# MoE tail rework: extra blocks moved earlier, result rows for k=5 and k=4 fetched early, final sum split differently between PE and DVE, with matching changes to the rare-case fallback

A Trainium2 kernel in raw Bass, reviewed for correctness before it was run.

## The reference

~~~python
import numpy as np
import jax
import jax.numpy as jnp
def _softmax(x, axis=-1):
    return jax.nn.softmax(x, axis=axis)
def _gelu(x):
    return jax.nn.gelu(x, approximate=True)
def _silu(x):
    return jax.nn.silu(x)
def _sigmoid(x):
    return jax.nn.sigmoid(x)
def _layernorm(x, axis=-1, eps=1e-05):
    m = jnp.mean(x, axis=axis, keepdims=True)
    v = jnp.var(x, axis=axis, keepdims=True)
    return (x - m) / jnp.sqrt(v + eps)
def _scatter_add(tgt, idx, src, axis=0):
    return tgt.at[idx].add(src)
def _segment_sum(src, seg, n):
    return jax.ops.segment_sum(src, seg, n)
kernel_name = 'mk_sandwich_d1_jaxref_r8_67650f'
def setup_inputs(seed: int=0):
    np.random.seed(seed)
    _w = jnp.asarray
    def _L0_attn_setup():
        import jax, jax.numpy as jnp
        import numpy as np
        B, T, C = (4, 512, 256)
        key = jax.random.key(seed)
        k0, k1, k2, k3 = jax.random.split(key, 4)
        s = 0.02
        x = jax.random.normal(k0, (B, T, C), jnp.float32)
        W_act = jax.random.normal(k1, (C, 2 * C), jnp.float32) * s
        W_val = jax.random.normal(k2, (C, C), jnp.float32) * s
        W_rec = jax.random.normal(k3, (C, 2 * C), jnp.float32) * s
        return {'x': x, 'W_act': W_act, 'W_val': W_val, 'W_rec': W_rec}
    _L0_attn_in = _L0_attn_setup()
    def _L0_ffn_setup():
        import jax, jax.numpy as jnp
        import numpy as np
        B, S, H = (2, 64, 256)
        E, I, K = (64, 176, 6)
        NS = 2
        SH_I = I * NS
        key = jax.random.key(seed)
        ks = jax.random.split(key, 6)
        s = 0.02
        return {'hidden_states': jax.random.normal(ks[0], (B, S, H), jnp.float32), 'gate_w': jax.random.normal(ks[1], (E, H), jnp.float32) * s, 'experts_w1': jax.random.normal(ks[2], (E, I, H), jnp.float32) * s, 'experts_w2': jax.random.normal(ks[3], (E, H, I), jnp.float32) * s, 'shared_gate_up': jax.random.normal(ks[4], (2 * SH_I, H), jnp.float32) * s, 'shared_down': jax.random.normal(ks[5], (H, SH_I), jnp.float32) * s}
    _L0_ffn_in = _L0_ffn_setup()
    _d = {'L0_attn_x': _L0_attn_in['x'], 'L0_attn_W_act': _L0_attn_in['W_act'], 'L0_attn_W_val': _L0_attn_in['W_val'], 'L0_attn_W_rec': _L0_attn_in['W_rec'], 'L0_ffn_gate_w': _L0_ffn_in['gate_w'], 'L0_ffn_experts_w1': _L0_ffn_in['experts_w1'], 'L0_ffn_experts_w2': _L0_ffn_in['experts_w2'], 'L0_ffn_shared_gate_up': _L0_ffn_in['shared_gate_up'], 'L0_ffn_shared_down': _L0_ffn_in['shared_down']}
    _x0 = _d['L0_attn_x']
    _d['L0_attn_x'] = jax.random.normal(jax.random.fold_in(jax.random.key(seed), 1), (2, 512, 256), dtype=_x0.dtype)
    del _x0
    return _d
def reference(L0_attn_x, L0_attn_W_act, L0_attn_W_val, L0_attn_W_rec, L0_ffn_gate_w, L0_ffn_experts_w1, L0_ffn_experts_w2, L0_ffn_shared_gate_up, L0_ffn_shared_down):
    def _L0_attn_ref(x, W_act, W_val, W_rec):
        import jax, jax.numpy as jnp
        import numpy as np
        B, T, C = (4, 512, 256)
        Bx, Tx, Cx = x.shape
        shifted = jnp.concatenate([jnp.zeros_like(x[:, :1]), x[:, :-1]], axis=1)
        ct = jnp.concatenate([shifted, x], axis=-1)
        xv = jax.nn.sigmoid(jax.nn.relu(jnp.einsum('btk,ck->btc', ct, W_act)))
        z = xv.reshape(Bx, Tx, Cx // 2, 2)
        re, im = (z[..., 0], z[..., 1])
        mag = jnp.sqrt(re * re + im * im)
        m = jax.lax.cummax(mag, axis=1)
        re, im = (re / m, im / m)
        def cmul(a, b):
            ar, ai = a
            br, bi = b
            return (ar * br - ai * bi, ar * bi + ai * br)
        re_p, im_p = jax.lax.associative_scan(cmul, (re, im), axis=1)
        kv = jnp.stack([re_p, im_p], axis=-1).reshape(Bx, Tx, Cx)
        r = jax.nn.sigmoid(jax.nn.relu(jnp.einsum('btk,ck->btc', ct, W_rec)))
        return jnp.einsum('btk,ck->btc', kv, W_val) * r ** 4
    def _L0_ffn_ref(hidden_states, gate_w, experts_w1, experts_w2, shared_gate_up, shared_down):
        import jax, jax.numpy as jnp
        import numpy as np
        B, S, H = (2, 64, 256)
        E, I, K = (64, 176, 6)
        NS = 2
        SH_I = I * NS
        orig_shape = hidden_states.shape
        x = hidden_states.reshape(-1, orig_shape[-1])
        router_logits = x @ gate_w.T
        probs = jax.nn.softmax(router_logits, axis=-1)
        topk_w, topk_idx = jax.lax.top_k(probs, K)
        topk_w = topk_w / jnp.sum(topk_w, axis=-1, keepdims=True)
        combine = jnp.sum(jax.nn.one_hot(topk_idx, E, dtype=x.dtype) * topk_w[..., None], axis=1)
        h = jax.nn.silu(jnp.einsum('th,eih->tei', x, experts_w1))
        y = jnp.einsum('tei,ehi->teh', h, experts_w2)
        routed_out = jnp.einsum('teh,te->th', y, combine)
        gu = x @ shared_gate_up.T
        g, u = jnp.split(gu, 2, axis=-1)
        shared_out = jax.nn.silu(g) * u @ shared_down.T
        return (routed_out + shared_out).reshape(orig_shape)
    x = L0_attn_x
    x = x + _layernorm(_L0_attn_ref(_layernorm(x, axis=-1), L0_attn_W_act, L0_attn_W_val, L0_attn_W_rec), axis=-1)
    x = x + _layernorm(_L0_ffn_ref(_layernorm(x, axis=-1), L0_ffn_gate_w, L0_ffn_experts_w1, L0_ffn_experts_w2, L0_ffn_shared_gate_up, L0_ffn_shared_down), axis=-1)
    return x
_drawn_inputs = setup_inputs
def setup_inputs(seed=0):
    import zlib
    import numpy as np
    out = dict(_drawn_inputs(seed))
    spreads = {}
    factors = {}
    for name, (base, spread) in spreads.items():
        noise = np.random.default_rng([zlib.crc32(name.encode()), seed]).standard_normal(out[name].shape)
        drawn = base * np.exp(spread * noise) if base else spread * noise
        out[name] = jnp.asarray(drawn.astype(out[name].dtype))
    for name, factor in factors.items():
        out[name] = (out[name] * factor).astype(out[name].dtype)
    return out
~~~

## The kernel before

This version passed the check below.

Parts that the change does not touch are left out, as marked.

~~~python
from contextlib import ExitStack
import concourse.bass as bass
from concourse import mybir
F32 = mybir.dt.float32
BF16 = mybir.dt.bfloat16
I32 = mybir.dt.int32
U32 = mybir.dt.uint32
U16 = mybir.dt.uint16
ALU = mybir.AluOpType
ACT = mybir.ActivationFunctionType
AX = mybir.AxisListType
P = 128
EPS = 1e-5
TOPK = 6
EXTRA = 2
RING = 8
SPAN = 1024
def moe_block(nc, x, w_act, w_rec, w_val, gate, pairs, w12, w2b, sgu, sd_a, sd_b, out):
    NTOK, C = x.shape
    NT = NTOK // P
    B = 2
    T = NTOK // B
    TB = T // P
    KC = C // P
    E = gate.shape[2]
    I = (w12.shape[2] - C) // KC
    IR = I - P
    HALF = 64
    PK = 2 * P + HALF + IR
    PW2 = KC * PK
    PW = pairs.shape[2]
    IS = sgu.shape[2] // 2
    SC = [(0, P), (P, P), (2 * P, IS - 2 * P)]
    NB = E + EXTRA
    NP = NB // 2
    X0 = E - 8
    W = C + E // 2
    YTRASH = TOPK * NTOK
    assert EXTRA == 2 and X0 % 2 == 0
    assert NT == 8 and KC == 2 and B == 2 and E % 2 == 0 and 0 < IR <= HALF and len(SC) == 3
    assert NTOK <= SPAN and PW == PW2 + 3 * C
    x_slots = nc.dram_tensor("x_slots", [E * SPAN + 2 * EXTRA * P, W], F32).ap()
    y_rows = nc.dram_tensor("y_rows", [YTRASH + (8 + EXTRA) * P, C], F32).ap()
    with ExitStack() as ctx:
        def sb(name, shape, dt=F32):
            return ctx.enter_context(nc.sbuf_tensor(name, shape, dt))
        def sem(name):
            return ctx.enter_context(nc.semaphore(name))
        bank = [ctx.enter_context(nc.psum_tensor(f"bank{i}", [P, 512], F32)) for i in range(8)]
        ident = sb("ident", [P, P])
        tri = sb("tri", [P, P], BF16)
        ones = sb("ones", [P, P], BF16)
# ... lines 53 to 64 left out
        sda_sb = sb("sda_sb", [P, 2, C])
        sdb_sb = sb("sdb_sb", [SC[2][1], C])
        x_sb = sb("x_sb", [P, NT, C])
        work = sb("work", [P, NT, C])
        work2 = sb("work2", [P, NT, C])
        early = sb("early", [P, 8 * W])
        xnT = early[:, 0:KC * B * (T + 1)].rearrange("p (k b t) -> p k b t", k=KC, b=B)
        xg = early[:].rearrange("p (n w) -> p n w", n=8)
        zbuf = sb("zbuf", [P, 2 * B * T])
        rare = sb("rare", [P, 2, NT], BF16)
        rare_no = sb("rare_no", [P, 1])
        Z = zbuf[:].rearrange("p (m b t) -> p m b t", m=2, b=B)
        yS = zbuf[:].rearrange("p (n d) -> p n d", n=8)
        rows = sb("rows", [P, NT, W])
        w_all = sb("w_all", [P, 2 * RING, PW])
        w_flat = w_all[:].rearrange("p j w -> p (j w)")
        LOW = TOPK // 2
        ya = [w_flat[:, NT * C * n:NT * C * (n + 1)].rearrange("p (c d) -> p c d", c=NT) for n in range(TOPK)]
        yb = w_flat[:, 0:2 * NT * C].rearrange("p (k c d) -> p k c d", k=2, c=NT)
        def scan_part(n, k):
            at = RING * PW + B * T * n
            return w_flat[:, at:at + B * T].rearrange("p (k t) -> p k t", k=k)
        hidT = sb("hidT", [P, 3, NTOK])
        hid_flat = hidT[:].rearrange("p a t -> p (a t)")
        diag = hidT[:].rearrange("p a t -> p (a t)").rearrange("p (c k t) -> p c k t", c=NT, k=LOW)
        empty_rows = hidT[:].rearrange("p a t -> p (a t)")[:, 0:8 * W].rearrange("p (n w) -> p n w", n=8)
        r4 = sb("r4", [P, NT, C])
        r4_flat = r4[:].rearrange("p c d -> p (c d)")
        prob, cw = (r4_flat[:, NT * E * n:NT * E * (n + 1)].rearrange("p (c e) -> p c e", c=NT) for n in range(2))
        xz = r4_flat[:, 2 * NT * E:2 * NT * E + EXTRA * W].rearrange("p (n w) -> p n w", n=EXTRA)
        x2nT = sb("x2nT", [P, KC, NTOK])
        first = [scan_part(n, B) for n in range(2)]
        mag2 = (first[0][:, 0, :], x2nT[:, 0, T:2 * T])
        inv = (first[0][:, 1, :], x2nT[:, 1, T:2 * T])
        peak = (first[1][:, 0, :], hid_flat[:, 8 * W:8 * W + T])
# ... lines 100 to 227 left out
        o_y_ps = sem("o_y_ps")
        o_y = sem("o_y")
        def scattered(s):
            return 16 * (s // 8 + 1)
        UNIT = (range(0, TB), range(TB, TB + 2), range(TB + 2, NT))
        def is_extra(s):
            return X0 <= s < X0 + EXTRA
        def expert(s):
            return s if s < X0 else s - EXTRA
        def home(q):
            return q % (2 * RING)
        def loaded(q):
            return 16 * (1 + (q >= 2 * RING))
        SECOND = (*((k, c) for u in (1, 2) for k in range(2, TOPK)[::-1] for c in UNIT[u]),
                  *((k, c) for k in (1, 0) for c in range(TB, NT)))
        WITHOUT = (10, 6)
        def sends_for(e):
            if e < WITHOUT[1]:
                return 10 + 2 * min(e, 3)
            return 20 if e < WITHOUT[0] else 24
        def product_at(n):
            half = T // 2
            return ((0, T), (T, half), (T + half, half))[n // 3]
        def product_in(n, g):
            rows, width = SC[n % 3][1], product_at(n)[1]
# ... lines 253 to 259 left out
        QUADS = (6, 26)
        LATE = 4
        LOOP_AT = 7
        EXTRA_AT = 18
        in_loop = range(2 * RING, E // 2)
        assert LATE * PW >= 4 * B * T and 8 * W + T <= 3 * NTOK
        UP = (1, 2, 4, 8)
        assert T % (2 * UP[-1]) == 0
        def parts(scratch, n):
            return tuple(scratch[:, k, 0:2 * n].rearrange("p (m n) -> p m n", m=2) for k in range(2))
        def factors(b, first, end, dist, scratch):
            n = (end - 1 - first) // (2 * dist) + 1
            return (Z[:, :, b, first:end:2 * dist], Z[:, :, b, first - dist:end - dist:2 * dist],
                    parts(scratch, n))
        CUT = 13 * T // 16
        def in_work(c):
            return work[:, c, :]
        def in_x(c):
            return x_sb[:, c, :]
        def in_sum(c):
            return sum_b[c // 2][:, C * (c % 2):C * (c % 2) + C]
        def in_row(c):
# ... lines 282 to 284 left out
        def _(sp):
# ... lines 286 to 304 left out
            def load_rows(s):
                sp.dma_start(xg[:, s % 8, :], x_slots[SPAN * s:SPAN * s + P, :]).then_inc(xg_in[s % 8], 16)
            for q in (*range(RING), *range(RING + LATE, 2 * RING)):
                load_pair(q)
# ... lines 309 to 314 left out
            for p in range(3):
                sp.wait_ge(sent_first[p], 16 * TOPK * TB // 3)
            for s in range(8):
                rows_sent(s)
# ... lines 319 to 323 left out
            def extra_expert(n):
                return sp.value_load(ext_i[0:1, n:n + 1], min_val=0, max_val=E - 1)
            def extra_first(n, e):
                by_k = w12[bass.ds(e, 1)].rearrange("e p n -> p (e n)")[:, 0:KC * I].rearrange("p (k i) -> p k i", k=KC)
                to_k = wx[:, 0:PW2].rearrange("p (k i) -> p k i", k=KC)
                sp.dma_start(to_k[:, :, P * n:P * n + P], by_k[:, :, 0:P]).then_inc(w_ext[n], 16)
                sp.dma_start(to_k[:, :, 2 * P + HALF * n:2 * P + HALF * n + IR], by_k[:, :, P:I]).then_inc(w_ext[n], 16)
            def extra_second(n, e):
                one = w12[bass.ds(e, 1)].rearrange("e p n -> p (e n)")
                sp.dma_start(wx[:, PW2 + C * n:PW2 + C * n + C], one[:, KC * I:KC * I + C]).then_inc(w_ext[n], 16)
                sp.dma_start(wx[HALF * n:HALF * n + IR, PW2 + 2 * C:PW],
                             w2b[bass.ds(e, 1)].rearrange("e p n -> p (e n)")).then_inc(w_ext[n], 16)
            for s in range(E - 8):
                sp.wait_ge(token_done, s // 2 + 1)
                if s + 8 <= WITHOUT[0]:
                    rows_sent(s + 8)
                load_rows(s + 8)
                for n in range(EXTRA):
                    if s == EXTRA_AT + 8 * n:
                        extra_rows(n)
                    elif s == EXTRA_AT + 8 * n + 2:
                        e = extra_expert(n)
                        extra_first(n, e)
                    elif s == EXTRA_AT + 8 * n + 4:
                        extra_second(n, e)
                n = (s - LOOP_AT) // 3
                if s >= LOOP_AT and (s - LOOP_AT) % 3 == 0 and n < len(in_loop):
                    q = in_loop[n]
                    sp.wait_ge(y_ps, q - 2 * RING + 1)
                    load_pair(q)
            with sp.If(sp.value_load(ext_i[0:1, 2 * EXTRA:2 * EXTRA + 1], min_val=0, max_val=1)):
                sp.wait_ge(y_ps, NP)
                for s in range(NB - 8, NB):
                    sp.wait_ge(scat[s % 8], scattered(s))
                for k in range(TOPK):
                    sp.dma_start(yr[:, k], zeros[:].unsqueeze(1).to_broadcast([P, NT, C])).then_inc(y_zero, 16)
                sp.wait_ge(y_zero, 16 * TOPK)
                with sp.Fori(0, E) as e:
                    sp.wait_ge(o_y, e * NT + 1)
                    sp.dma_start(ow12, w12[bass.ds(e, 1)].rearrange("e p n -> p (e n)")).then_inc(o_ld, 16)
                    sp.dma_start(ow2b, w2b[bass.ds(e, 1)].rearrange("e p n -> p (e n)")).then_inc(o_ld, 16)
            for s in range(NB - TOPK - 8, NB - TOPK):
                sp.wait_ge(scat[s % 8], scattered(s))
            for k in range(TOPK)[::-1]:
                s = NB - 1 - k
                sp.wait_ge(scat[s % 8], scattered(s))
                if k >= 2:
                    sp.dma_start(ya[k], yr[:, k]).then_inc(ya_in[k], 16)
            for p in range(4):
                sp.dma_start(yb[:, :, 2 * p:2 * p + 2, :], yr[:, 0:2, 2 * p:2 * p + 2, :]).then_inc(yb_in[p], 16)
            outv = out.rearrange("(c p) d -> p c d", p=P)
            for k in range(4):
                sp.wait_ge(fin_dve, k + 1)
                sp.dma_start(outv[:, 2 * k:2 * k + 2, :], work[:, 2 * k:2 * k + 2, :]).then_inc(out_done, 16)
            sp.wait_ge(out_done, 64)
        @block.gpsimd
        def _(pool):
            pool.memset(ident[:], 0.0).then_inc(consts, 1)
            pool.wait_ge(consts, 1)
            pool.affine_select(out=ident[:], in_=ident[:], compare_op=ALU.not_equal, fill=1.0, base=0,
                               pattern=[[-1, P]], channel_multiplier=1).then_inc(consts, 1)
            pool.memset(half_one[:, 0:1], 0.5).then_inc(consts, 1)
            pool.memset(half_one[:, 1:2], 1.0).then_inc(consts, 1)
            pool.memset(zeros[:], 0.0).then_inc(consts, 1)
            pool.memset(ones[:], 1.0).then_inc(consts, 1)
            pool.wait_ge(consts, 6)
            pool.affine_select(out=tri[:], in_=ones[:], compare_op=ALU.is_gt, fill=0.0, base=0,
                               pattern=[[1, P]], channel_multiplier=-1).then_inc(consts, 1)
            pool.memset(xnT[:, :, :, 0:1], 0.0).then_inc(consts, 1)
            pool.iota(row_no[:], [[0, 1]], base=0, channel_multiplier=1,
                      allow_small_or_imprecise_dtypes=True).then_inc(consts, 1)
            pool.memset(empty_rows, 0.0).then_inc(consts, 1)
            pool.wait_ge(consts, 10)
            pool.iota(empty_rows[:, :, C:W].bitcast(U16), [[P, 8], [0, E]], base=YTRASH, channel_multiplier=1
                      ).then_inc(consts, 1)
            pool.iota(spare_no[:], [[P, EXTRA]], base=E * SPAN, channel_multiplier=0,
                      allow_small_or_imprecise_dtypes=True).then_inc(consts, 1)
            pool.iota(turn_no[:, 0:TB], [[TOPK * NTOK + 1, TB]], base=TOPK * NTOK, channel_multiplier=NT,
                      allow_small_or_imprecise_dtypes=True).then_inc(consts, 1)
            pool.iota(turn_no[:, TB:NT], [[2, 2], [TOPK * NTOK + 1, 2]], base=TOPK * NTOK + TB, channel_multiplier=NT,
                      allow_small_or_imprecise_dtypes=True).then_inc(consts, 1)
            pool.memset(below[:, :, E:E + 2], 2e38).then_inc(consts, 1)
            pool.iota(expert8[:], [[0, TB], [SPAN // P, E]], base=0, channel_multiplier=0,
                      allow_small_or_imprecise_dtypes=True).then_inc(consts, 1)
            pool.iota(ext_no[:], [[1, EXTRA], [0, E]], base=0, channel_multiplier=0,
                      allow_small_or_imprecise_dtypes=True).then_inc(consts, 1)
            pool.iota(ext_e[:], [[0, EXTRA], [1, E]], base=0, channel_multiplier=0,
                      allow_small_or_imprecise_dtypes=True).then_inc(consts, 1)
            steps = [0]
            def mark(ins):
                steps[0] += 1
                ins.then_inc(pool_chain, 1)
            def link(ins):
                mark(ins)
                pool.wait_ge(pool_chain, steps[0])
            def scale(b, t0):
                m, v = mag2[b][:, t0:], inv[b][:, t0:]
                pool.wait_ge(inv_act, b + 1)
# ... lines 422 to 427 left out
                link(pool.tensor_tensor(Z[:, :, b, t0:], Z[:, :, b, t0:],
                                        inv[b][:, t0:].unsqueeze(1).to_broadcast([P, 2, T - t0]), ALU.mult))
            def level(b, first, dist):
                hi, lo, (pr, pi) = factors(b, first, T, dist, prod_pool)
                n = hi.shape[2]
# ... lines 433 to 447 left out
            for n in range(TOPK * TB):
                if n >= 3:
                    pool.wait_ge(sent_first[n % 3], 16 * (n // 3))
                send(TOPK - 1 - n // TB, n % TB).then_inc(sent_first[n % 3], 16)
            pool.wait_ge(slot_done, 2)
            for n, (k, c) in enumerate(SECOND):
# ... lines 454 to 458 left out
            for s in range(NB):
                if s == 4:
# ... lines 461 to 466 left out
                    for n in range(EXTRA):
                        pool.indirect_dma_start(x_slots, bass.IndirectOffsetOnAxis(
                            ap=ext_r[:, n:n + 1], axis=0), xz[:, n, :], None).then_inc(ext_fill, 16)
                pool.wait_ge(y_done, s + 1)
                pool.wait_ge(token_done, s // 2 + 1)
                pool.indirect_dma_start(y_rows, bass.IndirectOffsetOnAxis(ap=token_i[:, s % 32:s % 32 + 1].bitcast(U32), axis=0),
                                        yS[:, s % 8, :], None).then_inc(scat[s % 8], 16)
        @block.scalar
        def _(act):
            def first_rsqrt(q, c0, n=TB):
                act.wait_ge(var_done, q + 1)
                act.activation(rs0[:, c0:c0 + n], ve[:, c0:c0 + n], ACT.Abs_reciprocal_sqrt).then_inc(rs_act, 1)
            def normalise(q, dst, src, c0, first=2, n=TB):
                act.wait_ge(rstd_done, q + 1)
                act.wait_ge(shift_done, q + 1)
                for c in range(c0 + first, c0 + n):
                    act.activation(dst(c), src(c), ACT.Identity, bias=shift[:, c:c + 1],
                                   scale=rstd[:, c:c + 1]).then_inc(norm_act, 1)
            def gate_z(b):
                for m in range(2):
                    n = 2 * b + m
                    act.wait_ge(z_ps, n + 1)
                    act.activation(Z[:, m, b, :], bank[4 + n][:], ACT.Tanh, scale=0.5).then_inc(z_th, 1)
                    act.wait_ge(z_th, n + 1)
                    act.activation(Z[:, m, b, :], Z[:, m, b, :], ACT.Relu).then_inc(z_relu, 1)
# ... lines 492 to 496 left out
            def gate_r(k):
                rk = r4[:, 2 * k:2 * k + 2, :]
                act.wait_ge(r_ps, k + 1)
                act.activation(rk, bank[k][:].rearrange("p (c d) -> p c d", c=2), ACT.Tanh, scale=0.5).then_inc(r_th, 1)
                act.wait_ge(r_th, k + 1)
                act.activation(rk, rk, ACT.Relu).then_inc(r_relu, 1)
                act.wait_ge(r_relu, k + 1)
                act.activation(rk, rk, ACT.Square, scale=0.5, bias=half_one[:, 0:1]).then_inc(r_sq, 1)
                act.wait_ge(r_sq, k + 1)
                act.activation(rk, rk, ACT.Square).then_inc(r4_done, 1)
# ... lines 507 to 511 left out
            def copy_down(k):
                act.wait_ge(dn_ps, k + 1)
                act.activation(work[:, 2 * k:2 * k + 2, :], dn_b[k][:].rearrange("p (c d) -> p c d", c=2),
                               ACT.Copy).then_inc(dn_cp, 1)
            def turned(u):
                first, n, w = UNIT[u][0], len(UNIT[u]), P * (UNIT[u][0] % TB)
# ... lines 518 to 523 left out
            for k in range(KC):
                act.wait_ge(xnT_ps, k + 1)
                act.activation(xnT[:, k, 0, 1:T + 1], bank[k][:], ACT.Copy).then_inc(xnT_act, 1)
            normalise(1, in_work, in_x, TB)
            act.wait_ge(consts, 4)
            gate_z(0)
            first_inv(0)
            act.wait_ge(xnT_ps, 4)
            act.activation(xnT[:, 1, 1, 1:T + 1], bank[3][:], ACT.Copy).then_inc(xnT_act, 1)
            gate_z(1)
            gate_r(0)
# ... lines 535 to 563 left out
            for t in range(NP):
                u, h = t % 4, h_b[t % 2]
                act.wait_ge(h_ps, t + 1)
                if t >= 4:
                    act.wait_ge(y_ps, t - 3)
                else:
                    act.wait_ge(consts, 18)
                act.activation(hT[:, u, :], h[:, 0:2 * P], ACT.Silu).then_inc(h_done, 1)
                act.activation(hT_r[0:HALF + IR, u, :], h[0:HALF + IR, 2 * P:3 * P], ACT.Silu).then_inc(h_done, 1)
                for s in (2 * t, 2 * t + 1):
                    if E // 2 <= s < E // 2 + LOW * NT:
                        c, k = divmod(s - E // 2, LOW)
                        act.wait_ge(wk_done, 1)
                        act.activation(diag[:, c, k, :], ident[:], ACT.Copy, scale=wk[:, c, k:k + 1]).then_inc(diag_done, 1)
            act.wait_ge(ext_done, 1)
            with act.If(act.value_load(ext_i[0:1, 2 * EXTRA:2 * EXTRA + 1], min_val=0, max_val=1)):
                act.wait_ge(y_ps, NP)
                with act.Fori(0, E * NT) as n:
                    act.wait_ge(o_h_ps, n + 1)
                    act.activation(hT[:, 0, 0:P], h_b[0][:, 0:P], ACT.Silu).then_inc(o_h, 1)
                    act.activation(hT_r[0:IR, 0, :], h_b[0][0:IR, P:2 * P], ACT.Silu).then_inc(o_h, 1)
            for p in range(4):
                first_rsqrt(8 + p, 2 * p, 2)
                normalise(8 + p, in_work, in_sum if p else in_work, 2 * p, first=0, n=2)
        @block.tensor
        def _(pe):
            WARM = 30
# ... lines 591 to 646 left out
            def rank(u):
                a, z = UNIT[u][0], UNIT[u][-1] + 1
                pe.wait_ge(mask_done, u + 1)
                pe.matmul(rank_b[:, E * a:E * z], tri[:], mask[:, a:z, :].rearrange("p c e -> p (c e)"),
                          start=True, stop=False)
                for t in range(1, z):
                    c0 = max(a, t)
                    pe.matmul(rank_b[:, E * c0:E * z], ones[:], mask[:, c0 - t:z - t, :].rearrange("p c e -> p (c e)"),
                              start=False, stop=False)
                pe.matmul(rank_b[:, E * a:E * z], ones[:], expert8[:, 0:z - a, :].rearrange("p c e -> p (c e)"),
                          start=False, stop=True).then_inc(rank_ps, 1)
            def counts():
                pe.wait_ge(rare_done, 1)
                pe.matmul(count_b[:, E:E + 2 * NT], ones[:], rare[:].rearrange("p k c -> p (k c)"), start=True, stop=True)
                for t in range(NT):
                    mm = pe.matmul(count_b[:, 0:E], ones[:], mask[:, t, :], start=(t == 0), stop=(t == NT - 1))
                mm.then_inc(count_ps, 1)
            KEEP = 10
            def keep_warm(b, n):
                for _ in range(n):
                    pe.matmul(b[:], ident[:], attw[:, 0:2 * C], start=True, stop=True)
            pe.wait_ge(consts, 8)
            for _ in range(WARM):
                pe.transpose(bank[7][:, 0:P], ident[:], ident[:])
            pe.wait_ge(norm_dve, 2)
            pe.wait_ge(norm_act, 2)
            for mm in turn(0, in_work, bank[0:2]):
# ... lines 674 to 792 left out
            def turn_rows(t):
                if t >= 2:
                    pe.wait_ge(xT_done, t - 1)
                for i in range(2):
                    s = 2 * t + i
                    if is_extra(s):
                        pe.wait_ge(xz_in[s - X0], 16)
                    else:
                        pe.wait_ge(xg_in[expert(s) % 8], 16 * (expert(s) // 8 + 1))
# ... lines 802 to 835 left out
            for t in range(QUADS[1], NP):
                if t > QUADS[1] and t + 1 < NP:
                    turn_rows(t + 1)
                main(t)
                rest(t)
                if t == QUADS[1]:
                    output(t - 2, t - 1)
                else:
                    output(t - 1)
            output(NP - 1)
            def add_rows(k, c, rows):
                return pe.matmul(in_sum(c), diag[:, c, k, :], rows, start=(k == 2 and c % 2 == 0),
                                 stop=(k == 0 and c == 1))
            pe.wait_ge(h_done, 2 * NP)
            for _ in range(KEEP):
                pe.matmul(h_b[0][:], ident[:], x2nT[:, 0, 0:T], start=True, stop=True)
            pe.wait_ge(ext_done, 1)
            with pe.If(pe.value_load(ext_i[0:1, 2 * EXTRA:2 * EXTRA + 1], min_val=0, max_val=1)):
                with pe.Fori(0, E) as e:
                    pe.wait_ge(o_ld, 32 * e + 32)
                    for c in range(NT):
                        for k in range(KC):
                            pe.matmul(h_b[0][:, 0:P], ow12[:, I * k:I * k + P], x2nT[:, k, P * c:P * c + P],
                                      start=(k == 0), stop=(k == KC - 1))
                        for k in range(KC):
                            mm = pe.matmul(h_b[0][0:IR, P:2 * P], ow12[:, I * k + P:I * k + I],
                                           x2nT[:, k, P * c:P * c + P], start=(k == 0), stop=(k == KC - 1))
                        mm.then_inc(o_h_ps, 1)
                        pe.wait_ge(o_h, 2 * NT * e + 2 * c + 2)
                        pe.wait_ge(o_y, NT * e + c + 1)
                        pe.matmul(y_b[0][:, 0:C], hT[:, 0, 0:P], ow12[:, KC * I:KC * I + C], start=True, stop=False)
                        pe.matmul(y_b[0][:, 0:C], hT_r[0:IR, 0, :], ow2b, start=False, stop=True).then_inc(o_y_ps, 1)
            pe.wait_ge(diag_done, LOW * NT)
            pe.wait_ge(xT_done, NP)
            pe.wait_ge(y_done, NB)
            pe.wait_ge(ya_in[LOW], 16)
            for _ in range(KEEP // 2):
                pe.matmul(h_b[0][:], ident[:], x2nT[:, 0, 0:T], start=True, stop=True)
            pe.wait_ge(ya_in[2], 16)
            for c in range(NT):
                add_rows(2, c, ya[2][:, c, :])
            for p in range(4):
                pe.wait_ge(yb_in[p], 16)
                for c in (2 * p, 2 * p + 1):
                    for k in (1, 0):
                        mm = add_rows(k, c, yb[:, k, c, :])
                if p:
                    pe.wait_ge(high_done, 1)
                    pe.matmul(in_sum(2 * p), ident[:], work[:, 2 * p, :], start=False, stop=False)
                    mm = pe.matmul(in_sum(2 * p + 1), ident[:], work[:, 2 * p + 1, :], start=False, stop=True)
                mm.then_inc(sum_ps, 1)
        @block.vector
        def _(dve):
            count = [0]
            def mark(ins):
                count[0] += 1
                ins.then_inc(d, 1)
            def settle():
                dve.wait_ge(d, count[0])
            def link(ins):
# ... lines 896 to 903 left out
            def variances(c0, n=TB):
                settle()
                cs = slice(c0, c0 + n)
                dve.tensor_scalar(ve[:, cs], mv[:, cs, 1], EPS, None, ALU.add).then_inc(var_done, 1)
            def sharpen(q, c0, n=TB):
                cs = slice(c0, c0 + n)
# ... lines 910 to 933 left out
            def multiply(hi, lo, room):
# ... lines 935 to 939 left out
                link(dve.tensor_tensor(hi[:, 1], pr[:, 1], pi[:, 1], ALU.add))
            def level(b, first, end, dist):
                multiply(*factors(b, first, end, dist, prod[b]))
            def scan_blocks(b):
# ... lines 944 to 990 left out
            def choose(h):
# ... lines 992 to 1002 left out
                settle()
                dve.tensor_scalar(mask[:, at, :], left[:, at, 0:E], 2.5e38, None, ALU.is_gt).then_inc(mask_done, 1)
                dve.wait_ge(mask_done, h + 1)
                link(dve.tensor_tensor_scan(prob[:, at, :].rearrange("p c e -> p (c e)"),
# ... lines 1007 to 1010 left out
            def place(h):
# ... lines 1012 to 1016 left out
                                         ).then_inc(rank_read, 1)
                dve.wait_ge(rank_read, h + 1)
                for c in cs:
                    mark(dve.max(topk[:, c, :], key[:, c, :]))
                settle()
                dve.tensor_scalar(slot_i[:, at, 0:TOPK], topk[:, at, 0:TOPK], -1.0, None, ALU.add
                                  ).then_inc(slot_done, 1)
            def find_rare():
                mark(dve.tensor_scalar(rare[:, 0, :], topk[:, :, 0], float(SPAN * WITHOUT[0]), None, ALU.is_le))
                settle()
                dve.tensor_scalar(rare[:, 1, :], topk[:, :, 1], float(SPAN * WITHOUT[1]), None, ALU.is_le
                                  ).then_inc(rare_done, 1)
            def weigh(n):
                every = [P, NT, E]
                k = (n - 4) // 3
                if n == 0:
                    dve.wait_ge(lg_exp, 1)
                    link(dve.tensor_tensor(cw, prob, mask[:], ALU.mult))
                elif n == 1:
                    link(dve.tensor_reduce(wsum[:], cw, AX.X, ALU.add))
                elif n == 2:
                    link(dve.reciprocal(wnorm[:], wsum[:]))
                elif n == 3:
                    link(dve.tensor_tensor(cw, cw, wnorm[:].unsqueeze(2).to_broadcast(every), ALU.mult))
                elif n % 3 == 1:
                    link(dve.tensor_tensor(prob, key[:], topk[:, :, k:k + 1].to_broadcast(every), ALU.is_equal))
                elif n % 3 == 2:
                    link(dve.tensor_tensor(prob, prob, cw, ALU.mult))
                elif k < TOPK - 1:
                    link(dve.tensor_reduce(wk[:, :, k], prob, AX.X, ALU.add))
                else:
                    dve.tensor_reduce(wk[:, :, k], prob, AX.X, ALU.add).then_inc(wk_done, 1)
            shape = [P, EXTRA, E]
            before_b, upto_b = before[:].unsqueeze(1).to_broadcast(shape), upto[:].unsqueeze(1).to_broadcast(shape)
            count_all = total[:].unsqueeze(1).to_broadcast(shape)
            def count_blocks():
                dve.wait_ge(count_ps, 1)
                link(dve.tensor_copy(total[:], count_b[:, 0:E]))
                link(dve.tensor_scalar(full_i[:], total[:], float(P - 1), None, ALU.add))
                link(dve.tensor_scalar(full_i[:], full_i[:], 7, None, ALU.arith_shift_right))
                link(dve.tensor_scalar(full[:], full_i[:], -1.0, 0.0, ALU.add, ALU.max))
                link(dve.tensor_tensor_scan(upto[:], full[:], zeros[:, 0:E], 0.0, ALU.add, ALU.add))
                link(dve.tensor_tensor(before[:], upto[:], full[:], ALU.subtract))
                link(dve.tensor_reduce(rare_no[:], count_b[:, E:E + 2 * NT], AX.X, ALU.add))
                dve.scalar_tensor_tensor(rare_no[:], rare_no[:], float(EXTRA + 1), upto[:, E - 1:E], ALU.mult, ALU.add
                                         ).then_inc(count_read, 1)
            def find_extra():
                mark(dve.tensor_tensor(ext_a, before_b, ext_no[:], ALU.is_le))
                mark(dve.tensor_tensor(ext_b, upto_b, ext_no[:], ALU.is_gt))
                link(dve.scalar_tensor_tensor(ext_m, ext_no[:], 1.0, before_b, ALU.add, ALU.subtract))
                link(dve.tensor_tensor(ext_a, ext_a, ext_b, ALU.mult))
                link(dve.tensor_tensor(ext_b, ext_a, ext_e[:], ALU.mult))
                link(dve.tensor_reduce(ext_s[:, 0, :], ext_b, AX.X, ALU.add))
                mark(dve.tensor_tensor(ext_h, ext_e[:], ext_s[:, 0, :].unsqueeze(2).to_broadcast(shape), ALU.is_equal))
                link(dve.scalar_tensor_tensor(ext_b, ext_e[:], float(SPAN // P), ext_m, ALU.mult, ALU.add))
                link(dve.scalar_tensor_tensor(ext_b, ext_b, -float(E * SPAN // P), ext_no[:], ALU.add, ALU.subtract))
                link(dve.tensor_tensor(ext_b, ext_a, ext_b, ALU.mult))
                link(dve.tensor_reduce(ext_s[:, 1, :], ext_b, AX.X, ALU.add))
# ... lines 1075 to 1091 left out
            running_max(0)
            dve.tensor_scalar(Z[:, :, 0, CUT:], Z[:, :, 0, CUT:], 1.0, None, ALU.add).then_inc(z_plus, 1)
            dve.wait_ge(inv_act, 1)
            dve.wait_ge(pk, 1)
# ... lines 1096 to 1172 left out
            def take_rows(t):
# ... lines 1174 to 1178 left out
                if is_extra(s):
                    link(dve.tensor_tensor(ext_h, ext_h, xz[:, :, C:W].bitcast(U16), ALU.mult))
                    link(dve.tensor_reduce(ext_s[:, 2, :], ext_h, AX.X, ALU.add))
                    dve.tensor_copy(token_i[:, s % 32:s % 32 + 2], ext_s[:, 2, :]).then_inc(token_done, 1)
                else:
                    at = 2 * (W * (expert(s) % 8) + C) + expert(s)
                    dve.tensor_copy(token_i[:, s % 32:s % 32 + 2], early[:].bitcast(U16)[:, at:at + 2 * W + 2:2 * W + 1]
                                    ).then_inc(token_done, 1)
            def take_output(t):
                dve.wait_ge(y_ps, t + 1)
                for s in (2 * t, 2 * t + 1):
                    if s >= 8:
                        dve.wait_ge(scat[s % 8], scattered(s - 8))
                    dve.tensor_copy(yS[:, s % 8, :], y_b[s % 4][:, 0:C]).then_inc(y_done, 1)
            take_rows(0)
# ... lines 1194 to 1214 left out
            for t in range(QUADS[1], NP):
                if t > QUADS[1] and t + 1 < NP:
                    take_rows(t + 1)
                if t == QUADS[1]:
                    take_output(t - 2)
                take_output(t - 1)
            take_output(NP - 1)
            with dve.If(dve.value_load(ext_i[0:1, 2 * EXTRA:2 * EXTRA + 1], min_val=0, max_val=1)):
                dve.wait_ge(dn_cp, 4)
                dve.tensor_copy(nt0[:, 0:1], nt0[:, 0:1]).then_inc(o_y, 1)
                with dve.Fori(0, E) as e:
                    dve.wait_ge(o_y, e * NT + 1)
                    for c in range(NT):
                        dve.wait_ge(o_y_ps, e * NT + c + 1)
                        dve.scalar_tensor_tensor(work[:, c, :], y_b[0][:, 0:C], cw[:, c, bass.ds(e, 1)],
                                                 work[:, c, :], ALU.mult, ALU.add).then_inc(o_y, 1)
                dve.wait_ge(o_y, E * NT + 1)
            def final_add(p):
                cs = slice(2 * p, 2 * p + 2)
                dve.wait_ge(norm_act, 14 + 2 * p)
                dve.tensor_tensor(work[:, cs, :], work[:, cs, :], x_sb[:, cs, :], ALU.add).then_inc(fin_dve, 1)
            dve.wait_ge(dn_cp, 4)
            dve.wait_ge(wk_done, 1)
            for k in range(LOW, TOPK)[::-1]:
                dve.wait_ge(ya_in[k], 16)
                for c in range(NT):
                    mark(dve.scalar_tensor_tensor(work[:, c, :], ya[k][:, c, :], wk[:, c, k:k + 1], work[:, c, :],
                                                  ALU.mult, ALU.add))
                settle()
            dve.tensor_copy(nt0[:, 0:1], nt0[:, 0:1]).then_inc(high_done, 1)
            for p in range(4):
                dve.wait_ge(sum_ps, p + 1)
                if p == 0:
                    link(dve.tensor_tensor(work[:, 0:2, :], sum_b[0][:].rearrange("p (c d) -> p c d", c=2),
                                           work[:, 0:2, :], ALU.add))
                stats_of(in_sum if p else in_work, (2 * p, 2 * p + 1))
                variances(2 * p, 2)
                if p:
# ... lines 1253 to 1255 left out
def kernel(L0_attn_x, L0_attn_W_act, L0_attn_W_val, L0_attn_W_rec, L0_ffn_gate_w, L0_ffn_experts_w1,
# ... lines 1257 to 1262 left out
    KC = C // P
    E, I, _ = L0_ffn_experts_w1.shape
    IS = L0_ffn_shared_down.shape[1]
# ... lines 1266 to 1273 left out
    IR, HALF = I - P, 64
# ... lines 1275 to 1295 left out
    aps = {n: nc.dram_tensor(n, a.shape, F32, kind="ExternalInput").ap() for n, a in arrays.items()}
    out = nc.dram_tensor("out", (bx * tx, C), F32, kind="ExternalOutput").ap()
# ... lines 1298 to 1301 left out
~~~

## The change

The change shortens the tail of the MoE phase. The two overflow blocks move from positions 56 and 57 to 44 and 45. The result rows for k=5 and k=4 are fetched once the experts that normally produce them have scattered, rather than near the end. Tokens that break this assumption are counted as rare and sent to the existing fallback, which now also clears the rows already fetched. PE takes the weighted sums for k=4, 1, 0 and DVE takes k=5, 3, 2, with filler matmuls keeping PE busy between arrivals.

~~~diff
--- before.py
+++ after.py
@@ -32,9 +32,9 @@
     IS = sgu.shape[2] // 2
     SC = [(0, P), (P, P), (2 * P, IS - 2 * P)]
     NB = E + EXTRA
     NP = NB // 2
-    X0 = E - 8
+    X0 = E - 20
     W = C + E // 2
     YTRASH = TOPK * NTOK
     assert EXTRA == 2 and X0 % 2 == 0
     assert NT == 8 and KC == 2 and B == 2 and E % 2 == 0 and 0 < IR <= HALF and len(SC) == 3
@@ -70,9 +70,9 @@
         early = sb("early", [P, 8 * W])
         xnT = early[:, 0:KC * B * (T + 1)].rearrange("p (k b t) -> p k b t", k=KC, b=B)
         xg = early[:].rearrange("p (n w) -> p n w", n=8)
         zbuf = sb("zbuf", [P, 2 * B * T])
-        rare = sb("rare", [P, 2, NT], BF16)
+        rare = sb("rare", [P, 4, NT], BF16)
         rare_no = sb("rare_no", [P, 1])
         Z = zbuf[:].rearrange("p (m b t) -> p m b t", m=2, b=B)
         yS = zbuf[:].rearrange("p (n d) -> p n d", n=8)
         rows = sb("rows", [P, NT, W])
@@ -80,8 +80,9 @@
         w_flat = w_all[:].rearrange("p j w -> p (j w)")
         LOW = TOPK // 2
         ya = [w_flat[:, NT * C * n:NT * C * (n + 1)].rearrange("p (c d) -> p c d", c=NT) for n in range(TOPK)]
         yb = w_flat[:, 0:2 * NT * C].rearrange("p (k c d) -> p k c d", k=2, c=NT)
+        BY_PE = (4, 1, 0)
         def scan_part(n, k):
             at = RING * PW + B * T * n
             return w_flat[:, at:at + B * T].rearrange("p (k t) -> p k t", k=k)
         hidT = sb("hidT", [P, 3, NTOK])
@@ -233,8 +234,13 @@
         def is_extra(s):
             return X0 <= s < X0 + EXTRA
         def expert(s):
             return s if s < X0 else s - EXTRA
+        def position(e):
+            return e if e < X0 else e + EXTRA
+        EARLY = (E - 11, E - 7)
+        def complete(k):
+            return position(EARLY[TOPK - 1 - k] if k >= 4 else E - 1 - k)
         def home(q):
             return q % (2 * RING)
         def loaded(q):
             return 16 * (1 + (q >= 2 * RING))
@@ -333,9 +339,9 @@
                 sp.dma_start(wx[:, PW2 + C * n:PW2 + C * n + C], one[:, KC * I:KC * I + C]).then_inc(w_ext[n], 16)
                 sp.dma_start(wx[HALF * n:HALF * n + IR, PW2 + 2 * C:PW],
                              w2b[bass.ds(e, 1)].rearrange("e p n -> p (e n)")).then_inc(w_ext[n], 16)
             for s in range(E - 8):
-                sp.wait_ge(token_done, s // 2 + 1)
+                sp.wait_ge(token_done, position(s) // 2 + 1)
                 if s + 8 <= WITHOUT[0]:
                     rows_sent(s + 8)
                 load_rows(s + 8)
                 for n in range(EXTRA):
@@ -350,8 +356,15 @@
                 if s >= LOOP_AT and (s - LOOP_AT) % 3 == 0 and n < len(in_loop):
                     q = in_loop[n]
                     sp.wait_ge(y_ps, q - 2 * RING + 1)
                     load_pair(q)
+            def landed(first, last):
+                for s in range(first, last + 1):
+                    sp.wait_ge(scat[s % 8], scattered(s))
+            landed(complete(5) - 7, complete(5))
+            sp.dma_start(ya[5], yr[:, 5]).then_inc(ya_in[5], 16)
+            landed(complete(5) + 1, complete(4))
+            sp.dma_start(ya[4], yr[:, 4]).then_inc(ya_in[4], 16)
             with sp.If(sp.value_load(ext_i[0:1, 2 * EXTRA:2 * EXTRA + 1], min_val=0, max_val=1)):
                 sp.wait_ge(y_ps, NP)
                 for s in range(NB - 8, NB):
                     sp.wait_ge(scat[s % 8], scattered(s))
@@ -361,15 +374,12 @@
                 with sp.Fori(0, E) as e:
                     sp.wait_ge(o_y, e * NT + 1)
                     sp.dma_start(ow12, w12[bass.ds(e, 1)].rearrange("e p n -> p (e n)")).then_inc(o_ld, 16)
                     sp.dma_start(ow2b, w2b[bass.ds(e, 1)].rearrange("e p n -> p (e n)")).then_inc(o_ld, 16)
-            for s in range(NB - TOPK - 8, NB - TOPK):
-                sp.wait_ge(scat[s % 8], scattered(s))
-            for k in range(TOPK)[::-1]:
-                s = NB - 1 - k
-                sp.wait_ge(scat[s % 8], scattered(s))
-                if k >= 2:
-                    sp.dma_start(ya[k], yr[:, k]).then_inc(ya_in[k], 16)
+            landed(complete(4) + 1, complete(3))
+            sp.dma_start(ya[3], yr[:, 3]).then_inc(ya_in[3], 16)
+            landed(complete(3) + 1, NB - 1)
+            sp.dma_start(ya[2], yr[:, 2]).then_inc(ya_in[2], 16)
             for p in range(4):
                 sp.dma_start(yb[:, :, 2 * p:2 * p + 2, :], yr[:, 0:2, 2 * p:2 * p + 2, :]).then_inc(yb_in[p], 16)
             outv = out.rearrange("(c p) d -> p c d", p=P)
             for k in range(4):
@@ -573,9 +583,10 @@
                 for s in (2 * t, 2 * t + 1):
                     if E // 2 <= s < E // 2 + LOW * NT:
                         c, k = divmod(s - E // 2, LOW)
                         act.wait_ge(wk_done, 1)
-                        act.activation(diag[:, c, k, :], ident[:], ACT.Copy, scale=wk[:, c, k:k + 1]).then_inc(diag_done, 1)
+                        act.activation(diag[:, c, k, :], ident[:], ACT.Copy, scale=wk[:, c, BY_PE[k]:BY_PE[k] + 1]
+                                       ).then_inc(diag_done, 1)
             act.wait_ge(ext_done, 1)
             with act.If(act.value_load(ext_i[0:1, 2 * EXTRA:2 * EXTRA + 1], min_val=0, max_val=1)):
                 act.wait_ge(y_ps, NP)
                 with act.Fori(0, E * NT) as n:
@@ -656,13 +667,12 @@
                 pe.matmul(rank_b[:, E * a:E * z], ones[:], expert8[:, 0:z - a, :].rearrange("p c e -> p (c e)"),
                           start=False, stop=True).then_inc(rank_ps, 1)
             def counts():
                 pe.wait_ge(rare_done, 1)
-                pe.matmul(count_b[:, E:E + 2 * NT], ones[:], rare[:].rearrange("p k c -> p (k c)"), start=True, stop=True)
+                pe.matmul(count_b[:, E:E + 4 * NT], ones[:], rare[:].rearrange("p k c -> p (k c)"), start=True, stop=True)
                 for t in range(NT):
                     mm = pe.matmul(count_b[:, 0:E], ones[:], mask[:, t, :], start=(t == 0), stop=(t == NT - 1))
                 mm.then_inc(count_ps, 1)
-            KEEP = 10
             def keep_warm(b, n):
                 for _ in range(n):
                     pe.matmul(b[:], ident[:], attw[:, 0:2 * C], start=True, stop=True)
             pe.wait_ge(consts, 8)
@@ -843,13 +853,14 @@
                 else:
                     output(t - 1)
             output(NP - 1)
             def add_rows(k, c, rows):
-                return pe.matmul(in_sum(c), diag[:, c, k, :], rows, start=(k == 2 and c % 2 == 0),
+                return pe.matmul(in_sum(c), diag[:, c, BY_PE.index(k), :], rows, start=(k == BY_PE[0] and c % 2 == 0),
                                  stop=(k == 0 and c == 1))
+            def keep_busy(n):
+                for _ in range(n):
+                    pe.matmul(h_b[0][:], ident[:], x2nT[:, 0, 0:T], start=True, stop=True)
             pe.wait_ge(h_done, 2 * NP)
-            for _ in range(KEEP):
-                pe.matmul(h_b[0][:], ident[:], x2nT[:, 0, 0:T], start=True, stop=True)
             pe.wait_ge(ext_done, 1)
             with pe.If(pe.value_load(ext_i[0:1, 2 * EXTRA:2 * EXTRA + 1], min_val=0, max_val=1)):
                 with pe.Fori(0, E) as e:
                     pe.wait_ge(o_ld, 32 * e + 32)
@@ -867,14 +878,15 @@
                         pe.matmul(y_b[0][:, 0:C], hT_r[0:IR, 0, :], ow2b, start=False, stop=True).then_inc(o_y_ps, 1)
             pe.wait_ge(diag_done, LOW * NT)
             pe.wait_ge(xT_done, NP)
             pe.wait_ge(y_done, NB)
-            pe.wait_ge(ya_in[LOW], 16)
-            for _ in range(KEEP // 2):
-                pe.matmul(h_b[0][:], ident[:], x2nT[:, 0, 0:T], start=True, stop=True)
+            pe.wait_ge(ya_in[4], 16)
+            for c in range(NT):
+                add_rows(4, c, ya[4][:, c, :])
+            keep_busy(5)
+            pe.wait_ge(ya_in[3], 16)
+            keep_busy(3)
             pe.wait_ge(ya_in[2], 16)
-            for c in range(NT):
-                add_rows(2, c, ya[2][:, c, :])
             for p in range(4):
                 pe.wait_ge(yb_in[p], 16)
                 for c in (2 * p, 2 * p + 1):
                     for k in (1, 0):
@@ -1022,10 +1034,12 @@
                 dve.tensor_scalar(slot_i[:, at, 0:TOPK], topk[:, at, 0:TOPK], -1.0, None, ALU.add
                                   ).then_inc(slot_done, 1)
             def find_rare():
                 mark(dve.tensor_scalar(rare[:, 0, :], topk[:, :, 0], float(SPAN * WITHOUT[0]), None, ALU.is_le))
+                mark(dve.tensor_scalar(rare[:, 1, :], topk[:, :, 1], float(SPAN * WITHOUT[1]), None, ALU.is_le))
+                mark(dve.tensor_scalar(rare[:, 2, :], topk[:, :, 5], float(SPAN * (EARLY[0] + 1)), None, ALU.is_gt))
                 settle()
-                dve.tensor_scalar(rare[:, 1, :], topk[:, :, 1], float(SPAN * WITHOUT[1]), None, ALU.is_le
+                dve.tensor_scalar(rare[:, 3, :], topk[:, :, 4], float(SPAN * (EARLY[1] + 1)), None, ALU.is_gt
                                   ).then_inc(rare_done, 1)
             def weigh(n):
                 every = [P, NT, E]
                 k = (n - 4) // 3
@@ -1056,9 +1070,9 @@
                 link(dve.tensor_scalar(full_i[:], full_i[:], 7, None, ALU.arith_shift_right))
                 link(dve.tensor_scalar(full[:], full_i[:], -1.0, 0.0, ALU.add, ALU.max))
                 link(dve.tensor_tensor_scan(upto[:], full[:], zeros[:, 0:E], 0.0, ALU.add, ALU.add))
                 link(dve.tensor_tensor(before[:], upto[:], full[:], ALU.subtract))
-                link(dve.tensor_reduce(rare_no[:], count_b[:, E:E + 2 * NT], AX.X, ALU.add))
+                link(dve.tensor_reduce(rare_no[:], count_b[:, E:E + 4 * NT], AX.X, ALU.add))
                 dve.scalar_tensor_tensor(rare_no[:], rare_no[:], float(EXTRA + 1), upto[:, E - 1:E], ALU.mult, ALU.add
                                          ).then_inc(count_read, 1)
             def find_extra():
                 mark(dve.tensor_tensor(ext_a, before_b, ext_no[:], ALU.is_le))
@@ -1220,8 +1234,12 @@
                 take_output(t - 1)
             take_output(NP - 1)
             with dve.If(dve.value_load(ext_i[0:1, 2 * EXTRA:2 * EXTRA + 1], min_val=0, max_val=1)):
                 dve.wait_ge(dn_cp, 4)
+                for k in (5, 4):
+                    dve.wait_ge(ya_in[k], 16)
+                    mark(dve.tensor_copy(ya[k], zeros[:].unsqueeze(1).to_broadcast([P, NT, C])))
+                settle()
                 dve.tensor_copy(nt0[:, 0:1], nt0[:, 0:1]).then_inc(o_y, 1)
                 with dve.Fori(0, E) as e:
                     dve.wait_ge(o_y, e * NT + 1)
                     for c in range(NT):
@@ -1234,9 +1252,9 @@
                 dve.wait_ge(norm_act, 14 + 2 * p)
                 dve.tensor_tensor(work[:, cs, :], work[:, cs, :], x_sb[:, cs, :], ALU.add).then_inc(fin_dve, 1)
             dve.wait_ge(dn_cp, 4)
             dve.wait_ge(wk_done, 1)
-            for k in range(LOW, TOPK)[::-1]:
+            for k in (5, 3, 2):
                 dve.wait_ge(ya_in[k], 16)
                 for c in range(NT):
                     mark(dve.scalar_tensor_tensor(work[:, c, :], ya[k][:, c, :], wk[:, c, k:k + 1], work[:, c, :],
                                                   ALU.mult, ALU.add))
~~~

## The check

The check is the build for the chip, then a run in the instruction-level simulator with its race detector on. The run must end, and the outputs must be finite and agree with the reference within bounds. The ways it can end:

A. it passes
B. a data race: two accesses to the same memory (SBUF, PSUM or DRAM) that nothing orders, a PSUM bank conflict among them
C. a semaphore race: a wait that different increments can meet, or an increment or clear that is not ordered with a wait and can change what the wait sees
D. deadlock or hang: instructions wait on each other for ever, whether the build finds the cycle, the simulator stops, or the run times out
E. NaN or inf turns up in an output or on the way
F. wrong values: finite, but they differ from the reference by more than the check allows
G. a read of memory that was never written or still holds another tile's data, or an access out of bounds
H. the build refuses the kernel: no space, an operand or instruction that the hardware rules do not allow, or a check of the builder such as low-precision accumulation
I. the chip stops the program with an error

## The review, before the run

Numbers used: E=64, NB=66, NP=33, PW=1504. The extras sit at s=44,45 (t=22), so experts 44..63 take positions 46..65.

**Row ring.** `load_rows(s + 8)` overwrites the xg slot of expert s. `sp.wait_ge(token_done, position(s) // 2 + 1)` follows the shifted position; s=55 waits for 29, which is pair t=28 and holds expert 55. Expert 44 is loaded at s=36, well before t=23. Safe.

**Weight ring.** Pair q=31 is loaded at s=52, needing `token_done` 28 and `y_ps` 16, and is used at t=32. No cycle. Extra weights and rows are still issued at s=18..30, before t=22. t=22 now falls inside the `QUADS` range, whose body is not shown, but `turn_rows` and `take_rows` test `is_extra` generically.

**Early fetches.** complete(5)=55, complete(4)=59, complete(3)=62. `landed(48, 55)` covers all eight `scat` semaphores at 112. DVE waits for scatter s-8 before it refills that yS slot, so increments from two scatters do not mix on one semaphore.
- ya[5] is w_flat 10240..12287, slots 6 to 8, pairs 22 to 24, last read at t=25. Scatter 55 implies t=27 is finished.
- ya[4] covers slots 5 and 6, which are also finished.
- Later scatters write other k rows or trash rows unless a token is rare.
- Overflow rows land at 44 and 45, before 55.

**Rare test.** `topk` holds slot+1, so `> SPAN*54` means expert 54 or above for k=5, and `> SPAN*58` means 58 or above for k=4. `rare` and both `4 * NT` ranges agree. For roughly uniform routing the two new conditions give about 0.007 expected tokens in 1024, so the fallback flag should stay 0.

**PE sum.** `BY_PE = (4, 1, 0)` is used alike by the diag writer and by `BY_PE.index(k)`. The start flag falls on k=4, even c, so the odd half overwrites on cleared bits. PE still waits for `xT_done`, `y_done` and `diag_done` first. `keep_busy` writes `h_b[0]` after `add_rows(4)`, so `sum_b` must not include that bank; the allocation is not shown, and this is a smaller doubt.

**DVE chain semaphore, the least trusted place.** `mark` does `count[0] += 1` while the program is being built and attaches `ins.then_inc(d, 1)`. `settle` emits `dve.wait_ge(d, count[0])`. The new code inside `with dve.If(...)` calls `mark(dve.tensor_copy(ya[k], ...))` for k=5 and 4 and then `settle()`. The build-time count therefore rises by 2 on every build, while the two increments of `d` run only if the branch is taken. The old branch body never used `mark`; it signalled through `o_y`.

Suppose N marks precede the If and the flag is 0. After the If, the k=5 loop issues eight marked `scalar_tensor_tensor` instructions, so `d` can reach N+8. Its `settle()` waits for N+2+8. DVE is the engine that would have to supply the missing two, and it is blocked on that wait. No Else branch adds them and `count[0]` is not restored.

DVE then never issues the `high_done` increment. PE stops at `pe.wait_ge(high_done, 1)` for p=1, and SP waits for `fin_dve` without end. Output is never stored. Only a run that takes the fallback balances the count.

**Fallback only.** The zeroing DMAs to `yr[:, 4]` and `yr[:, 5]` are issued with no wait by SP for the early reads of the same rows. This does not run when the flag is 0.

**Numerics.** Only the order of summation changes. Shapes of the zero copy (`zeros` broadcast to [P, NT, C]) are legal.

Chances: A 4%, B 3%, C 1%, D 88%, E 0.5%, F 2%, G 0.5%, H 0.5%, I 0.5%.

Forecast: D

## The result

The version deadlocked.

~~~text
DeadlockException: Deadlock detected!
simulate(): machine quiescent with 41 timeline(s) still parked — deadlock:
  core 0 I-1407: parked on SemWait { wait: SyncWait { sync_type: semaphore, id: 113, ant_name: Some("var_done"), wait_mode: sem_ge_imm, wait_value: Some(9), wait_reg: None }, receive_overhead_ns: 8 }
  core 0 I-1409: parked on DeviceAcquire { device: Engine { engine: Activation, component: WAIT_STAGE }, role: OTHER, parts: DeviceParts { mask: 65535, mode: 0 } }
  core 0 I-2668: parked on DeviceAcquire { device: Engine { engine: PE, component: WAIT_STAGE }, role: OTHER, parts: DeviceParts { mask: 65535, mode: 0 } }
  core 0 I-2668: parked on SemWait { wait: SyncWait { sync_type: semaphore, id: 224, ant_name: Some("high_done"), wait_mode: sem_ge_imm, wait_value: Some(1), wait_reg: None }, receive_overhead_ns: 29 }
  core 0 I-2669: parked on DeviceAcquire { device: Engine { engine: PE, component: WAIT_STAGE }, role: OTHER, parts: DeviceParts { mask: 65535, mode: 0 } }
  core 0 I-2671: parked on DeviceAcquire { device: Engine { engine: PE, component: WAIT_STAGE }, role: OTHER, parts: DeviceParts { mask: 65535, mode: 0 } }
  core 0 I-2672: parked on DeviceAcquire { device: Engine { engine: PE, component: WAIT_STAGE }, role: OTHER, parts: DeviceParts { mask: 65535, mode: 0 } }
  core 0 I-2673: parked on DeviceAcquire { device: Engine { engine: PE, component: WAIT_STAGE }, role: OTHER, parts: DeviceParts { mask: 65535, mode: 0 } }
  core 0 I-2674: parked on DeviceAcquire { device: Engine { engine: PE, component: WAIT_STAGE }, role: OTHER, parts: DeviceParts { mask: 65535, mode: 0 } }
  core 0 I-2676: parked on DeviceAcquire { device: Engine { engine: PE, component: WAIT_STAGE }, role: OTHER, parts: DeviceParts { mask: 65535, mode: 0 } }
  core 0 I-2677: parked on DeviceAcquire { device: Engine { engine: PE, component: WAIT_STAGE }, role: OTHER, parts: DeviceParts { mask: 65535, mode: 0 } }
  core 0 I-2679: parked on DeviceAcquire { device: Engine { engine: PE, component: ISSUE_QUEUE }, role: OTHER, parts: DeviceParts { mask: 65535, mode: 0 } }
  core 0 I-3688: parked on SemWait { wait: SyncWait { sync_type: semaphore, id: 112, ant_name: Some("d"), wait_mode: sem_ge_imm, wait_value: Some(278), wait_reg: None }, receive_overhead_ns: 11 }
  core 0 I-3797: parked on SemWait { wait: SyncWait { sync_type: semaphore, id: 96, ant_name: Some("barrier_Pool_Activation_PE_DVE_SP_gather"), wait_mode: sem_ge_imm, wait_value: Some(4), wait_reg: None }, receive_overhead_ns: 8 }
[cut]
~~~

## The repair

A later version passed the same check. Against the failing version:

~~~diff
--- before.py
+++ after.py
@@ -1229,23 +1229,22 @@
             for t in range(QUADS[1], NP):
                 if t > QUADS[1] and t + 1 < NP:
                     take_rows(t + 1)
                 if t == QUADS[1]:
                     take_output(t - 2)
                 take_output(t - 1)
             take_output(NP - 1)
             with dve.If(dve.value_load(ext_i[0:1, 2 * EXTRA:2 * EXTRA + 1], min_val=0, max_val=1)):
                 dve.wait_ge(dn_cp, 4)
-                for k in (5, 4):
-                    dve.wait_ge(ya_in[k], 16)
-                    mark(dve.tensor_copy(ya[k], zeros[:].unsqueeze(1).to_broadcast([P, NT, C])))
-                settle()
-                dve.tensor_copy(nt0[:, 0:1], nt0[:, 0:1]).then_inc(o_y, 1)
+                dve.wait_ge(ya_in[5], 16)
+                dve.wait_ge(ya_in[4], 16)
+                dve.tensor_copy(w_flat[:, 4 * NT * C:6 * NT * C].rearrange("p (c d) -> p c d", d=C),
+                                zeros[:].unsqueeze(1).to_broadcast([P, 2 * NT, C])).then_inc(o_y, 1)
                 with dve.Fori(0, E) as e:
                     dve.wait_ge(o_y, e * NT + 1)
                     for c in range(NT):
                         dve.wait_ge(o_y_ps, e * NT + c + 1)
                         dve.scalar_tensor_tensor(work[:, c, :], y_b[0][:, 0:C], cw[:, c, bass.ds(e, 1)],
                                                  work[:, c, :], ALU.mult, ALU.add).then_inc(o_y, 1)
                 dve.wait_ge(o_y, E * NT + 1)
             def final_add(p):
                 cs = slice(2 * p, 2 * p + 2)
~~~

## Why

**The lines.** On DVE, the change puts this inside `with dve.If(...)`:

- `mark(dve.tensor_copy(ya[k], zeros[:].unsqueeze(1).to_broadcast([P, NT, C])))` for k=5 and k=4
- `settle()`

`mark` runs `count[0] += 1` in Python while the program is built, and attaches `ins.then_inc(d, 1)` to the instruction. `settle` emits `dve.wait_ge(d, count[0])` with the count of that moment. The count rises by 2 on every build. The two increments of `d` happen only when the branch is taken. There is no Else that adds them, and the count is not put back.

**The arithmetic.** Let N be the marks issued before the If. In code order DVE then has the If, the waits on `dn_cp` and `wk_done`, and the loop `for k in (5, 3, 2)`. Its k=5 trip issues eight marked `scalar_tensor_tensor` instructions and then `settle()`.

With the branch not taken, `d` can reach N+8, while that first `settle()` asks for N+2+8. The tool shows a wait on `d` for 278. If this is that `settle()`, N is 268 and `d` stops at 276. N cannot be counted from the listing because parts of the DVE block are left out.

**Who waits for whom.** DVE's k=5 `settle()` comes before its `high_done` increment and before `variances(0, 2)`. The only further source of `d` increments that the listing shows is DVE code after the wait, so DVE waits on itself. The parked waits on PE and ACT follow:

- PE waits on `high_done` for 1, at `pe.wait_ge(high_done, 1)`, which its p=1 trip reaches first.
- ACT waits on `var_done` for 9. That is `first_rsqrt(8 + p, ...)` at p=0, which waits for q+1 = 9.

The PE `DeviceAcquire` entries from I-2669 on fit instructions queued behind the blocked I-2668. The list is cut, so SP's place is not visible. By the code, it would stop at `fin_dve`.

**The repair.** The cure is to drop `mark` and `settle` from the branch. Nothing in it now raises `count[0]`, so the first `settle()` after the If asks only for increments that always happen.

The replacement keeps the ordering by other means. One `tensor_copy` clears `w_flat[:, 4 * NT * C:6 * NT * C]`, columns 8192 to 12287, which is exactly ya[4] followed by ya[5]. It carries the `o_y` increment that the dummy `nt0` copy carried before. Merging the two copies keeps the step at one increment, so every `e * NT + 1` wait still fits. `dve.wait_ge(o_y, E * NT + 1)` at the branch's end can pass only after the clear is complete. PE's `o_y` waits inside its own branch put the clear before `add_rows(4, ...)`.

Writing the two `ya_in` waits as separate lines instead of a loop has nothing to do with the fault. The earlier extra blocks, the early fetches, the new rare test and the PE/DVE split stay as they were in the version that passed.

**Not settled.** The evidence fits a branch not taken, since a taken branch would have balanced the count. Nothing printed shows the fallback executing, so neither run can be taken as a test of its code. That includes SP's zeroing DMAs to `yr[:, k]`, which SP issues with no wait for the early reads of rows 5 and 4. The repair leaves them unchanged.

## On a chip

Yes. With the flag at 0, DVE would wait for a value of `d` that only its own later instructions could supply, so the kernel would hang until the execution timeout. This rests on the code and on the Trainium skill's page "Debugging Trainium Hangs", which lists unsatisfiable semaphore waits as a cause of kernel hangs. No chip run is shown.

## The review in hindsight

The review was right. The deciding step was to separate build time from run time: "The build-time count therefore rises by 2 on every build, while the two increments of `d` run only if the branch is taken." It then carried N through the If to the first `settle()` and obtained N+10 wanted against N+8 available. That fits the parked wait on `d` for 278 with N=268.

It also named the next stop, `pe.wait_ge(high_done, 1)` at p=1; the tool shows PE parked on `high_done` for 1. Comparing with the old branch body, which "never used `mark`", made the new use stand out.

Its smaller doubt, whether `keep_busy` writes a bank that `sum_b` also uses, is answered for the path that ran: the repair leaves the PE code untouched and passed. Its remark on the zeroing DMAs in the fallback is neither confirmed nor refuted by the runs.

## What to carry to other kernels

When a helper counts semaphore increments in a Python variable at build time, check every use inside a runtime If or loop. The variable advances once per emitted instruction, while the semaphore advances once per execution. Work out the first wait after the branch for the branch not taken as well as taken. One way out is to signal completion inside the branch on a semaphore whose waits lie in matching branches, as the repair does with `o_y`; the counts of those waits still have to be checked.
